# A change to a kernel

A Trainium2 kernel in Tile. Each change is traced through the code before it is run; then its result is given, and at the end why.

## The inputs

From the reference program:

~~~python
kernel_name = 'mk_metaformer_d1_conv_nchw256_00edd8'
~~~

The reference program's inputs, by name, type and shape:

~~~text
x: float32 [4, 256, 32, 32]
L0_conv_norm_w: float32 [256]
L0_conv_norm_b: float32 [256]
L0_conv_skip_scale: float32 [1]
L0_conv_m_inw: float32 [4, 256, 64]
L0_conv_m_convw: float32 [4, 128, 4]
L0_conv_m_convb: float32 [4, 128]
L0_conv_m_xpw: float32 [4, 36, 128]
L0_conv_m_dtw: float32 [4, 128, 4]
L0_conv_m_dtb: float32 [4, 128]
L0_conv_m_alog: float32 [4, 128, 16]
L0_conv_m_d: float32 [4, 128]
L0_conv_m_outw: float32 [4, 64, 128]
L0_conv_qdw_w: float32 [4, 64, 3]
L0_conv_qdw_b: float32 [4]
L0_conv_qpw_w: float32 [4, 4, 1]
L0_conv_qpw_b: float32 [4]
L0_conv_rdw_w: float32 [256, 1, 3]
L0_conv_rdw_b: float32 [256]
L0_conv_rpw_w: float32 [256, 256, 1]
L0_conv_rpw_b: float32 [256]
L0_conv_fdw_w: float32 [512, 1, 3]
L0_conv_fdw_b: float32 [512]
L0_conv_fpw_w: float32 [256, 512, 1]
L0_conv_fpw_b: float32 [256]
L0_conv_lc_w: float32 [256, 1, 3]
L0_conv_lc_b: float32 [256]
L0_conv_attn_inw: float32 [768, 256]
L0_conv_attn_inb: float32 [768]
L0_conv_attn_outw: float32 [256, 256]
L0_conv_attn_outb: float32 [256]
L0_conv_lgn_w: float32 [256]
L0_conv_lgn_b: float32 [256]
L0_conv_fc_w: float32 [256, 512]
L0_conv_fc_b: float32 [256]
L0_conv_dwc_w: float32 [256, 1, 3, 3]
L0_conv_dwc_b: float32 [256]
L0_conv_proj_w: float32 [256, 256]
L0_conv_proj_b: float32 [256]
L0_ffn_Wg: float32 [256, 8]
L0_ffn_bg: float32 [8]
L0_ffn_W1: float32 [8, 256, 1024]
L0_ffn_b1: float32 [8, 1024]
L0_ffn_W2: float32 [8, 1024, 256]
L0_ffn_b2: float32 [8, 256]
~~~

## The kernel

This version passes the check below. Parts that the changes do not touch are left out, as marked.

~~~python
from contextlib import ExitStack
import concourse.bass as bass
import concourse.tile as tile
from concourse import mybir
from concourse.bass import ds, ts
from concourse.masks import make_identity
from concourse._compat import with_exitstack
F32 = mybir.dt.float32
AF = mybir.ActivationFunctionType
ALU = mybir.AluOpType
AX = mybir.AxisListType
P = 128
C = 256
NC2 = C // P
HH = WW = 32
N = HH * WW
HALF = 512
NB, DM, DIN, DS, DTR, KC = 4, 64, 128, 16, 4, 4
NHEAD, HD = 8, 32
NE, DFF = 8, 1024
NHC = DFF // P
LEFT = KC - 1
_VECS = [
# ... lines 24 to 27 left out
    ("fdw_w", 12), ("lc_w", 6), ("dwc_w", 18), ("b1", NE * NHC),
]
_AT = {}
_ncol = 0
for _n, _k in _VECS:
    _AT[_n] = _ncol
# ... lines 34 to 41 left out
def kernel_body(ctx: ExitStack, tc: tile.TileContext, *args):
    nc = tc.nc
    B = args[0].shape[0]
    fpool = ctx.enter_context(tc.tile_pool(name="flag", bufs=1))
# ... lines 46 to 54 left out
def network(
    ctx: ExitStack,
    tc: tile.TileContext,
    x: bass.AP,
    vecs: bass.AP,
    inwT: bass.AP,
    xpwT: bass.AP,
    dtwT: bass.AP,
    moutT: bass.AP,
    qdwT: bass.AP,
    qpwT: bass.AP,
    rpwT: bass.AP,
    fpwT: bass.AP,
    wqkT: bass.AP,
    wvT: bass.AP,
    vbias: bass.AP,
    aoutT: bass.AP,
    fcT: bass.AP,
    projT: bass.AP,
    Wg: bass.AP,
    bg: bass.AP,
    W1: bass.AP,
    W2: bass.AP,
    b2: bass.AP,
    out: bass.AP,
    sums=None,
    bad=None,
):
    nc = tc.nc
# ... lines 84 to 90 stand in the diff
    XL = [dram.tile([P, NC2, N], F32, name=f"XL_{b}") for b in range(B)]
    XD = {b: dram.tile([P, NC2, N], F32, name=f"XD_{b}") for b in (2, 3) if b < B}
    V = cpool.tile([P, NCOL], F32, name="V")
    nc.scalar.dma_start(V, vecs)
    def col(name, i=0, rows=slice(0, P)):
        at = _AT[name] + i
        return V[rows, at : at + 1]
    ident = cpool.tile([P, P], F32, name="ident")
    make_identity(nc, ident)
    ones_mean = cpool.tile([P, P], F32, name="ones_mean")
    nc.gpsimd.memset(ones_mean, 1.0 / C)
    eps6 = cpool.tile([P, 1], F32, name="eps6")
    nc.gpsimd.memset(eps6, 1e-6)
    eps5 = cpool.tile([P, 1], F32, name="eps5")
    nc.gpsimd.memset(eps5, 1e-5)
    eps11 = cpool.tile([P, 1], F32, name="eps11")
    nc.gpsimd.memset(eps11, 1e-11)
    added = cpool.tile([P, 1], F32, name="added")
    nc.gpsimd.memset(added, ADDED)
# ... lines 110 to 116 stand in the diff
        name="act8", bufs=8
# ... lines 118 to 124 stand in the diff
        name="spread", bufs=4, space=bass.MemoryType.DRAM
    ) as spread:
        XN = {}
        def place_xn(b):
            xn = XN[b] = act8.tile([P, NC2, N + LEFT], F32, tag="a8", name=f"xn_{b}")
            nc.gpsimd.memset(xn[:, :, 0:LEFT], 0.0)
            for c in range(NC2):
                nc.sync.dma_start(xn[:, c, LEFT:], x[b, ts(c, P), :])
        place_xn(0)
        later = []
        def load(ap, name, eng=None):
            t = wp.tile(list(ap.shape), F32, name=name)
            if eng is None:
# ... lines 138 to 166 left out
        def later_weights():
# ... lines 168 to 175 left out
            for i in range(4):
                nc.sync.dma_start(qpwT_s[32 * i : 32 * i + NB, :], qpwT)
                if i % 2 == 0:
                    at = _AT["qdw_b"]
                    nc.sync.dma_start(qdw_b[32 * i : 32 * i + NB, :], vecs[0:NB, at : at + 1])
# ... lines 181 to 191 left out
            for i in range(4):
                at = _AT["qk_b"] + i // 2
                nc.sync.dma_start(
                    qk_b[ts(i, HD), :], vecs[ds(64 * (i % 2), HD), at : at + 8 : 2]
# ... lines 196 to 208 left out
            for m in range(NC2):
                for ci in range(NC2):
                    nc.tensor.transpose(
                        turned[:, ds(m * C + ci * P, P)], aoutT_s[:, ci, ts(m, P)], ident
                    )
            yield 1
            nc.vector.tensor_tensor(
                ob, obp[:, 0:NC2], V[:, _AT["attn_outb"] : _AT["attn_outb"] + NC2], ALU.add
# ... lines 217 to 227 left out
            nc.vector.tensor_tensor(
                prb, prp[:, 0:NC2], V[:, _AT["proj_b"] : _AT["proj_b"] + NC2], ALU.add
# ... lines 230 to 238 left out
            nc.vector.tensor_tensor(
                fcT_s, fcT_s, fcm.to_broadcast([P, 2 * NC2, C]), ALU.subtract
            )
            fbp = ps_tile("fbp")
            for c in range(NC2):
                nc.tensor.matmul(
                    fbp[:, 0:1], ones_mean, col("fc_b", c), start=(c == 0), stop=(c == NC2 - 1)
                )
            yield 1
            nc.vector.tensor_tensor(
                fcb, V[:, _AT["fc_b"] : _AT["fc_b"] + NC2], fbp[:, 0:1].to_broadcast([P, NC2]),
# ... lines 250 to 270 left out
        GD, GS = DIN // 32, DS // 4
        states = [ts(i, 32) for i in range(4)]
        quads = wp.tile([P, 32], F32, name="quads")
        nc.vector.tensor_reduce(quads, ident.rearrange("p (s g) -> p g s", s=4), AX.X, ALU.add)
        A = wp.tile([P, GD, NB, GS], F32, name="A")
# ... lines 276 to 279 left out
        al = act4.tile([P, GD, NB * DS], F32, tag="a4", name="al")
        logs = vecs[:, _AT["alog"] : _AT["alog"] + NB * DS]
# ... lines 282 to 285 left out
        def weights():
            for n in range(NB):
                diag = a2(f"diag_{n}").rearrange("p (k d) -> p k d", k=KC)
                at = _AT["convw"] + n * KC
                nc.vector.tensor_tensor(
                    diag, ident.rearrange("p (a d) -> p a d", a=1).to_broadcast([P, KC, P]),
                    V[:, at : at + KC].rearrange("p (k a) -> p k a", a=1).to_broadcast([P, KC, P]),
                    ALU.mult,
                )
                taps = ps(f"taps_{n}")
# ... lines 296 to 299 left out
                for i in range(2):
                    r = ts(i, DM)
                    nc.vector.tensor_tensor(
                        inwk[r, n], taps[r].rearrange("p (k d) -> p k d", k=KC)[:, ts(i, 2), :],
                        inuT_s[r, n].rearrange("p (a d) -> p a d", a=1).to_broadcast([DM, 2, DIN]),
                        ALU.mult,
                    )
            for n in range(NB):
                xp = ps(f"xpw_{n}")
                nc.tensor.transpose(xp[0:DTR, 0:P], xpwT_s[:, n, 0:DTR], ident)
# ... lines 310 to 312 left out
                wd = ps(f"wd_{n}")
                nc.tensor.matmul(wd[:, 0:P], xpw[:, 0:P], dtw_s[:, n, :], start=True, stop=True)
                nc.scalar.copy(wdt[:, n, :], wd[:, 0:P])
            for i, r in enumerate(states):
                nc.scalar.activation(
                    A[r].rearrange("p g n s -> p (g n s)"),
# ... lines 319 to 321 left out
                    AF.Exp,
                )
            yield 1
            nc.vector.tensor_scalar(A, A, -1.0, None, ALU.mult)
            nc.vector.tensor_scalar(skips, ident, col("skip"), None, ALU.mult)
            for n in range(NB):
                nc.vector.tensor_scalar(keeps[:, n, :], ident, col("dskip", n), None, ALU.mult)
        def ps(name):
            return psum.tile([P, HALF], F32, tag="ps", name=name)
        def a8(name, shape=(P, NC2, N)):
            return act8.tile(list(shape), F32, tag="a8", name=name)
        def a8_padded(name):
            t = act8.tile([P, NC2, N + 2], F32, tag="a8", name=name)
            nc.gpsimd.memset(t[:, :, 0:1], 0.0)
            nc.gpsimd.memset(t[:, :, N + 1 : N + 2], 0.0)
            return t
        def a4(name, shape=(P, N)):
            return act4.tile(list(shape), F32, tag="a4", name=name)
        def a2(name, rows=P):
            return act2.tile([rows, HALF], F32, tag="a2", name=name)
        def half(h):
            return ts(h, HALF)
# ... lines 344 to 348 left out
        def root(r, var, eps, scale=1.0):
            log_exp()
            nc.scalar.activation(r, var, AF.Ln, bias=eps, scale=scale)
            nc.scalar.activation(r, r, AF.Exp, scale=-0.5)
        def product(name, w, co, chunks, kept=None, at=0):
            out = ps(name)
            if kept is not None:
                nc.tensor.matmul(out, ident, kept, start=True, stop=False)
# ... lines 357 to 362 left out
        def column_mean(name, chunks):
            out = ps(name)
            for ci, chunk in enumerate(chunks):
                nc.tensor.matmul(
                    out, ones_mean, chunk, start=(ci == 0), stop=(ci == len(chunks) - 1)
# ... lines 368 to 378 left out
        def depthwise3(dst, c, src, c_src, w, wi, bias):
            nc.scalar.activation(
                dst[:, c, :], src[:, c_src, 0:N], AF.Identity, bias=bias, scale=col(w, 3 * wi)
            )
            yield 1
            for k in (1, 2):
                nc.vector.scalar_tensor_tensor(
                    dst[:, c, :], src[:, c_src, k : k + N], col(w, 3 * wi + k), dst[:, c, :],
# ... lines 387 to 389 left out
        def depthwise3_both(dst, src, w, bias):
            for k in range(3):
                for c in range(NC2):
                    if k == 0:
                        nc.vector.tensor_scalar(
                            dst[:, c, :], src[:, c, 0:N], col(w, 3 * c), col(bias, c),
                            ALU.mult, ALU.add,
                        )
                    else:
                        nc.vector.scalar_tensor_tensor(
                            dst[:, c, :], src[:, c, k : k + N], col(w, 3 * c + k), dst[:, c, :],
# ... lines 401 to 406 left out
        def first_normalised():
            xn = XN[0]
            def part(c, h):
                return xn[:, c, ds(LEFT + h * HALF, HALF)]
# ... lines 411 to 421 left out
            for h in range(2):
                root(r1[:, half(h)], var[h], eps6)
                root(r2[:, half(h)], var[h], eps11, scale=1.0 + 1e-5)
# ... lines 425 to 434 left out
        def normalised(b):
            place_xn(b)
            xn = XN[b]
            def part(c, h):
                return xn[:, c, ds(LEFT + h * HALF, HALF)]
# ... lines 440 to 448 left out
            for h in range(2):
# ... lines 450 to 457 left out
                root(r2[:, half(h)], var, eps11, scale=1.0 + 1e-5)
# ... lines 459 to 473 left out
        def own_taps(b, c, xl):
            xd = a4(f"taps_{b}_{c}")
            nc.scalar.activation(
                xd, xl, AF.Identity, bias=col("fdw_b", c), scale=col("fdw_w", 3 * c + 1)
            )
            yield 1
            for k, to, at in (
                (0, slice(1, N), slice(0, N - 1)), (2, slice(0, N - 1), slice(1, N)),
# ... lines 482 to 494 left out
        T = {}
        LEAD = 3
        NSTEP = GS * GD
        def where(n):
            return n // 2, slice((n % 2) * DM, (n % 2) * DM + DM)
        def stack_x(b, n, h):
# ... lines 501 to 503 left out
            for i in range(2):
                nc.sync.dma_start(
                    T[b, n, "xd"][ts(i, DM), half(h)],
                    XN[b][rows, c, ds(1 + 2 * i + h * HALF, HALF)],
                )
        def project_u(b, n, h):
            up = T[b, n, h, "up"] = ps(f"up_{b}_{n}_{h}")
            xd = T[b, n, "xd"]
            nc.tensor.matmul(up, inwk[:, n, 1, :], xd[:, half(h)], start=True, stop=False)
            if h == 0:
                nc.tensor.matmul(
                    up[:, 1:HALF], inwk[:, n, 0, :], xd[:, 0 : HALF - 1], start=False, stop=True
                )
            else:
                nc.tensor.matmul(
                    up, inwk[:, n, 0, :], xd[:, ds(HALF - 1, HALF)], start=False, stop=True
                )
        def project_z(b, n, h):
            c, rows = where(n)
            zp = T[b, n, h, "zp"] = ps(f"zp_{b}_{n}_{h}")
            nc.tensor.matmul(
                zp, inzT_s[rows, c, :], XN[b][rows, c, ds(LEFT + h * HALF, HALF)],
# ... lines 526 to 541 left out
        def project_dt(b, n, h):
            dtp = T[b, n, h, "dtp"] = ps(f"dtp_{b}_{n}_{h}")
# ... lines 544 to 546 left out
        def softplus(b, n, h):
            dtp = T[b, n, h, "dtp"]
            low = T[b, n, h, "low"] = a2(f"low_{b}_{n}_{h}")
            over = T[b, n, h, "over"] = a2(f"over_{b}_{n}_{h}")
            nc.scalar.activation(low, dtp, AF.Abs, bias=col("dtb", n))
            nc.scalar.activation(over, dtp, AF.Relu, bias=col("dtb", n))
            nc.scalar.activation(low, low, AF.Exp, scale=-1.0)
            nc.scalar.activation(low, low, AF.Ln, bias=one)
        def sum_dt(b, n, h, eng=nc.gpsimd):
            both = T[b, n, h, "dt"] = actd.tile([P, 2, HALF], F32, tag="dt", name=f"dt_{b}_{n}_{h}")
            eng.tensor_tensor(both[:, 0, :], T[b, n, h, "low"], T[b, n, h, "over"], ALU.add)
        def times_u(b, n, h, eng=nc.gpsimd):
            both = T[b, n, h, "dt"]
            eng.tensor_tensor(
# ... lines 561 to 571 stand in the diff
                nc.tensor.matmul(
                    cp[ts(h, 2 * DS)], xpwT_s[:, n, DTR:], T[b, n, "u"][:, half(h)],
                    start=True, stop=True,
                )
        def copy_c(b, n):
            c_rows = a2(f"c_{b}_{n}", 4 * DS)
            nc.scalar.copy(c_rows, T[b, n, "cp"][0 : 4 * DS])
            for h in range(2):
                cd = T[b, n, h, "cd"] = spread.tile(
                    [DS, HALF], F32, tag="cd", name=f"cd_{b}_{n}_{h}"
                )
                nc.sync.dma_start(cd, c_rows[ds(2 * DS * h + DS, DS), :])
        def spread_c(b, n, h, q):
            t = T[b, n, h, "cs", q] = actc.tile([P, HALF], F32, tag="cs", name=f"cs_{b}_{n}_{h}_{q}")
            for i, r in enumerate(states):
                s = 4 * q + i
                nc.sync.dma_start(t[r], T[b, n, h, "cd"][s : s + 1, :].to_broadcast([32, HALF]))
        def spread_b(b, n, h, q):
            bs = T[b, n, h, "bs", q] = ps(f"bs_{b}_{n}_{h}_{q}")
            for i, r in enumerate(states):
                s = DTR + 4 * q + i
                nc.tensor.matmul(
                    bs[r], xpwT_s[:, n, s : s + 1].to_broadcast([P, 32]),
                    T[b, n, "u"][:, half(h)], start=True, stop=True,
                )
        def decay(b, n, h, i):
# ... lines 598 to 613 stand in the diff
            hs = a2(f"hs_{b}_{n}_{h}_{i}")
            if h == 0 and i == 0:
                T[b, n, "last"] = small.tile([P, NSTEP], F32, tag="last", name=f"last_{b}_{n}", bufs=2)
            last = T[b, n, "last"][:, i : i + 1]
            nc.vector.tensor_tensor_scan(
                hs, T[b, n, h, "dA", i], dBu, 0.0 if h == 0 else last, ALU.mult, ALU.add
            )
            if h == 0:
                ends.append((last, hs[:, HALF - 1 : HALF]))
            if ends and (h == 1 or len(ends) > 2):
                nc.scalar.copy(*ends.pop(0))
            dA = T[b, n, h, "dA", i]
            nc.gpsimd.tensor_tensor(dA, hs, T[b, n, h, "cs", q], ALU.mult)
        def sums_of(b, n, h, q):
            if q == 0:
                T[b, n, h, "yp"] = ps(f"yp_{b}_{n}_{h}")
                nc.tensor.matmul(
                    T[b, n, h, "yp"], keeps[:, n, :], T[b, n, "u"][:, half(h)],
                    start=True, stop=False,
                )
            for g in range(GD):
                nc.tensor.matmul(
                    T[b, n, h, "yp"][ts(g, 32)], quads, T[b, n, h, "dA", q * GD + g],
                    start=False, stop=(q == GS - 1),
                )
        def gather(b, n, h):
            y, z = a2(f"y_{b}_{n}_{h}"), T[b, n, "z"][:, half(h)]
            nc.scalar.copy(y, T[b, n, h, "yp"])
            nc.gpsimd.tensor_tensor(z, y, z, ALU.mult)
        def project_out(b, n, h):
# ... lines 644 to 646 left out
            op = T[b, c, h, "op"] = ps(f"op_{b}_{c}_{h}")
            nc.tensor.matmul(
                op, skips, XN[b][:, c, ds(LEFT + h * HALF, HALF)], start=True, stop=False
# ... lines 650 to 655 left out
        def add_skip(b, n, h):
# ... lines 657 to 661 left out
            nc.scalar.copy(XM[b][:, c, ds(1 + h * HALF, HALF)], T[b, c, h, "op"])
        before = {
            1: [(sums_of, GS - 1)], 3: [(gather,)], 6: [(project_out,)], 8: [(add_skip,)],
        }
# ... lines 666 to 677 left out
        parts = [(b, n, h) for b in range(B) for n in range(NB) for h in range(2)]
        def first_part():
# ... lines 680 to 682 left out
            for h in range(2):
# ... lines 684 to 689 left out
                if h == 0:
# ... lines 691 to 694 left out
                    for g in range(GD):
# ... lines 696 to 707 left out
        def scan(at, i, stop):
            b, n, h = parts[at]
            q, g = divmod(i, GD)
            if g == 1 and q + 1 < GS:
                spread_b(b, n, h, q + 1)
            if at > 0:
                for what, *args in before.get(i, ()):
                    if parts[at - 1] not in finished:
                        what(*parts[at - 1], *args)
            if at + 1 < len(parts):
                for what, *args in behind.get(i, ()):
                    if what is not spread_b or not stop:
                        what(*parts[at + 1], *args)
            nb, nn = (b, n + 1) if n + 1 < NB else (b + 1, 0)
            if nb < B:
                for what, *args in group[h].get(i, ()):
                    what(nb, nn, *args)
            if g == 0 and q + 1 < GS:
                spread_c(b, n, h, q + 1)
            if g == 1 and q > 0:
                sums_of(b, n, h, q - 1)
            ahead = i + LEAD
            if ahead < NSTEP:
# ... lines 731 to 741 stand in the diff
            finished.add(part)
            sums_of(*part, GS - 1)
            yield 1
            gather(*part)
            yield 2
            project_out(*part)
            yield 1
            add_skip(*part)
            yield 1
        def resume(at):
            spread_b(*parts[at], 0)
            for i in range(LEAD):
                decay(*parts[at], i)
            inflow(*parts[at], 0)
        XM2 = {}
        def convolutions(b):
            beside = b < B - 1
            xl = XM2[b] = a8_padded(f"xl_{b}")
            nc.sync.dma_start(xl[:, :, 1 : N + 1], XL[b])
# ... lines 761 to 771 left out
            qd, qs = ps(f"qd_{b}"), a2(f"qs_{b}")
            for k in range(3):
                for i in range(4):
                    h, c = divmod(i, 2)
                    nc.tensor.matmul(
                        qd[ts(i, 32)], qdwT_s[:, ds((3 * c + k) * NB, 32)],
                        xm[:, c, ds(k + h * HALF, HALF)],
# ... lines 779 to 784 left out
            def gate(c):
                gp = []
                for h in range(2):
                    gp.append(ps(f"gp_{b}_{c}_{h}"))
# ... lines 789 to 805 left out
            def gating():
                yield from in_turn(range(NC2), gate, keep)
                for c in range(NC2):
                    nc.gpsimd.tensor_tensor(
                        xm[:, c, 1 : N + 1], gs[c], xm[:, c, 1 : N + 1], ALU.mult
# ... lines 811 to 814 left out
            def mixed(at, r):
                co, h = at
                inner = xl[:, co, ds(1 + h * HALF, HALF)]
# ... lines 818 to 823 left out
            def own(at, r):
                co, h = at
                nc.scalar.copy(xl[:, co, ds(1 + h * HALF, HALF)], r)
            side = in_turn(
                CO_H if beside else [], lambda at: product(
                    f"fx_{b}_{at[0]}_{at[1]}", fpwT_s, at[0],
                    [d[0][:, ci, half(at[1])] for ci in range(NC2)],
                    xl[:, at[0], ds(1 + at[1] * HALF, HALF)],
# ... lines 832 to 837 left out
            def residual(at, r):
                co, h = at
                inner = xm[:, co, ds(1 + h * HALF, HALF)]
# ... lines 841 to 847 left out
            gated = in_turn(
                CO_H, lambda at: product(
                    f"rp_{b}_{at[0]}_{at[1]}", rpwT_s, at[0],
                    [first[1][:, ci, half(at[1])] for ci in range(NC2)],
                    xm[:, at[0], ds(1 + at[1] * HALF, HALF)] if beside else None,
# ... lines 853 to 865 left out
            yield from in_turn(
                CO_H, lambda at: product(
# ... lines 868 to 872 left out
                    xl[:, at[0], ds(1 + at[1] * HALF, HALF)] if beside else None,
# ... lines 874 to 877 left out
        def largest(b, g, q, k):
            each = a2(f"each_{b}_{g}")[:, 0 : 8 * N // P].rearrange(
                "p (i t h) -> p i t h", i=4, h=2
            )
            for i in range(4):
                r = ts(i, HD)
                for qt in range(N // P):
                    for h in range(2):
                        sp = ps(f"sp_{b}_{g}_{i}_{qt}_{h}")
# ... lines 887 to 892 left out
            mneg = a2(f"mneg_{b}_{g}")[:, 0 : 4 * N // P].rearrange("p (i a) -> p i a", a=1)
# ... lines 894 to 896 left out
            tp = ps(f"mT_{b}_{g}")
            nc.tensor.transpose(tp[0 : 4 * N // P, 0:P], mneg.rearrange("p i a -> p (i a)"), ident)
            mT = a2(f"mT_{b}_{g}", 4 * N // P)[:, 0:P]
            nc.scalar.copy(mT, tp[0 : 4 * N // P, 0:P])
            rows = a4(f"mrow_{b}_{g}")
            for i in range(4):
                nc.sync.dma_start(
                    rows[HD * i : HD * i + 1, :].rearrange("a (t x) -> a t x", x=P),
                    mT[ts(i, N // P), :],
# ... lines 906 to 908 left out
        NK = N // P
        def prepared(b):
            xm2 = XM2[b]
            v8 = a8(f"v8_{b}").rearrange("p c (t x) -> p (c t) x", x=C)
            def values(t2):
                vp = ps(f"vp_{b}_{t2}")
# ... lines 915 to 921 left out
            yield from in_turn(
                range(NK // 2), values,
# ... lines 924 to 930 left out
            yield from in_turn(
                [(g, w, h) for g in range(2) for w in range(2) for h in range(2)],
                lambda at: product(
                    f"qkp_{b}_{at[0]}_{at[1]}_{at[2]}", wqkT_s[:, :, 2 * at[1] + at[0], :], 0,
                    [xm2[:, ci, ds(1 + at[2] * HALF, HALF)] for ci in range(NC2)],
                ),
                lambda at, r: nc.scalar.activation(
                    qk[at[0]][:, at[1], half(at[2])], r, AF.Identity,
                    bias=qk_b[:, 2 * at[1] + at[0] : 2 * at[1] + at[0] + 1],
                ),
            )
        def attention(b):
            v8, qk = QKV.pop(b)
            rows = [
                largest(b, g, qk[g][:, 0, :], qk[g][:, 1, :]) if shifted else None
                for g in range(2)
            ]
            yield 1
# ... lines 949 to 955 stand in the diff
                        sts[i], k[r, ts(kt, P)], q[r, half(h)], start=True, stop=not shifted
                    )
                    if shifted:
                        nc.tensor.matmul(
                            sts[i], ones[HD * i : HD * i + 1, :],
                            rows[g][HD * i : HD * i + 1, half(h)], start=False, stop=True,
                        )
                es = [a2(f"e_{b}_{g}_{h}_{kt}_{i}") for i in range(4)]
                for i in range(4):
                    ins = nc.scalar.activation(es[i], sts[i], AF.Exp, scale=1.0 / HD**0.5)
                T["exps"] = ins if b == B - 1 else None
                return es
            log_exp()
            ahead = logits(*steps[0])
            pairs, accs, ending = [], [None, None], []
            def sum_pair():
                kt, acc, es = pairs.pop()
                for i in range(4):
                    nc.tensor.matmul(
                        acc[ts(i, HD)], ones[:, 0:HD], es[i], start=(kt == 1), stop=(kt == NK - 1)
                    )
            def end_block(g, h, values, total):
# ... lines 978 to 980 left out
                if shifted:
                    nc.scalar.activation(low, low, AF.Exp, scale=-1.0)
                else:
                    nc.vector.tensor_reduce(sums[:, 0, at : at + 1], total, AX.X, ALU.max)
                    nc.scalar.activation(
                        low, low, AF.Exp, scale=-1.0, accum_out=sums[:, 1, at : at + 1]
                    )
                nc.vector.tensor_tensor(out, values, low, ALU.mult)
            for at, (g, h, kt) in enumerate(steps):
                es = ahead
                if pairs and (kt % 2 or at > len(steps) - 6):
                    sum_pair()
# ... lines 993 to 999 stand in the diff
                        start=(kt == 0), stop=(kt == NK - 1),
                    )
                if kt % 2 == 0:
                    first = es
                else:
                    for i in range(4):
                        nc.vector.tensor_tensor(first[i], first[i], es[i], ALU.add)
                    pairs.append((kt, accs[1], first))
                    if ending:
                        end_block(*ending.pop())
                if kt == NK - 1:
                    ending.append((g, h, *accs))
# ... lines 1012 to 1027 left out
        def inverse_deviation(name, xc, alone, quick=False):
# ... lines 1029 to 1034 left out
            if alone:
# ... lines 1036 to 1041 left out
                for h in range(2):
                    root(r[:, half(h)], var[h], eps5)
                yield 1
            elif quick:
                sq, var = [], []
                for at in range(6):
# ... lines 1048 to 1051 left out
                    if 4 <= at:
                        root(r[:, half(at - 4)], var[at - 4], eps5)
                    yield 1
            else:
                for h in range(2):
# ... lines 1057 to 1060 left out
                    root(r[:, half(h)], var, eps5)
# ... lines 1062 to 1066 left out
        def joined(b):
# ... lines 1068 to 1073 left out
            both = [xloc[:, ci, :] for ci in range(NC2)] + oT
            yield from in_turn(
                CO_H, lambda at: product(
                    f"fc_{b}_{at[0]}_{at[1]}", fcT_s, at[0],
                    [v[:, half(at[1])] for v in both],
# ... lines 1079 to 1086 left out
            for c in range(NC2):
                nc.scalar.activation(
                    xc[:, c, :], xc[:, c, :], AF.Gelu, bias=col("lgn_b", c), scale=col("lgn_w", c)
# ... lines 1090 to 1094 left out
        def around(b):
            xc = XC.pop(b)
            mv = small.tile([P, NC2, 2], F32, tag="mv", name=f"mv_{b}")
            for c in range(NC2):
                st = small.tile([P, 2, 6], F32, tag="bn", name=f"bn_{b}_{c}", bufs=2)
# ... lines 1100 to 1104 left out
            root(rs[:, :, 0:1], mv[:, :, 1:2], eps5)
# ... lines 1106 to 1126 left out
            for k in (0, 1, 2, 3, 5, 6, 7, 8):
                (to_i, at_i), (to_j, at_j) = (edge(d - 1) for d in divmod(k, 3))
# ... lines 1129 to 1181 left out
        def judged():
# ... lines 1183 to 1190 left out
            nc.tensor.matmul(any_[0:1, 0:1], ones_mean[:, 0:1], most, start=True, stop=True)
            yield 4
            nc.vector.tensor_scalar(bad, any_[0:1, 0:1], 0.0, None, ALU.is_gt)
        def tiles():
# ... lines 1195 to 1209 left out
                s = order[n][0]
                return experts.counted >= experts.image_of(s) and (s < rest or s in tables)
            def sent(n):
                return T.get(("sent", experts.image_of(order[n][0])))
            tables_of = set()
            def table(n):
                tables_of.add(n)
                s, i = order[n]
                if s < rest and i == 0:
                    tables[s] = experts.series(s, temp)
            def load(n):
                s, i = order[n]
                if n == 0:
# ... lines 1223 to 1232 stand in the diff
                s, i = order[n]
                xs[n] = act4.tile(
                    [P, len(experts.blocks(s)), experts.ROW], F32, tag="a4", name=f"xs_{n}"
                )
                experts.rows(s, i, tables[s], xs[n])
            def front(n):
                s, i = order[n]
                got[n] += experts.front(
                    n, s, i, tables[s], xs.pop(n),
                    act4.tile([P, NC2, experts.width(s)], F32, tag="a4", name=f"xT_{n}"),
                )
            def ahead(n, at):
                if experts.placed and wide not in tables:
# ... lines 1246 to 1261 left out
            for n in range(len(order)):
                while n not in got or len(got[n]) == 4:
                    ahead(n, NHC)
# ... lines 1265 to 1276 left out
                hs = [
                    act8.tile(
                        [P, NHC // pieces, experts.width(s)], F32, tag="a8", name=f"hs_{n}_{k}"
# ... lines 1280 to 1334 left out
        with tc.manual_schedule(engines=ALL):
# ... lines 1336 to 1339 left out
            for b in range(B):
                for p in range(PARTS):
                    at = b * PARTS + p
                    stop = b > 0 and p == PARTS // 2 - 1 or at == len(parts) - 1
# ... lines 1344 to 1349 left out
                    if at == len(parts) - 1:
                        start(tiles())
                    for i in range(NSTEP):
# ... lines 1353 to 1376 left out
            start(
                flagged(finish_part(len(parts) - 1), "whole", B - 1),
# ... lines 1379 to 1393 left out
            for b in range(SOON):
                experts.turn(b, a8(f"o_{b}"))
        experts.run(experts.tables, a8, a4, a2)
def queue_behind(tc, ins, other):
    tc.add_manual_dep(
        ins.ins, other.ins.name,
        mybir.DependencyInfo(mybir.DependencyClass.NoSync, mybir.DependencyReason.DATA),
        reason="order of one queue",
    )
class Experts:
    T = 256
    SERIES = (8, 8, 21, 8)
    WIDE = 3
# ... lines 1407 to 1415 stand in the diff
        NTOK = self.NTOK = B * N
        self.NTILE = max(NTOK * 2 // T + k - -(-k * (REST + 1) // T) for k in range(NE + 1))
        PITCH = self.PITCH = NTOK + T + P
        self.SPARE = NE * PITCH
        md = ctx.enter_context(
            tc.tile_pool(name="moe_dram", bufs=1, space=bass.MemoryType.DRAM)
        )
        self.XS = md.tile([self.SPARE + T + P, self.ROW], F32, name="XS")
        self.Y = md.tile([NTOK + P, C], F32, name="Y")
        m0 = self.m0 = ctx.enter_context(tc.tile_pool(name="moe0", bufs=1))
        blank = self.blank = m0.tile([P, 1, self.ROW], F32, name="blank")
        nc.gpsimd.memset(blank, 0.0)
        nc.gpsimd.iota(
# ... lines 1429 to 1436 left out
        nc.gpsimd.dma_start(Wg_s, Wg)
        bg_s = self.bg_s = m0.tile([P, NE], F32, name="bg_s")
        nc.gpsimd.dma_start(bg_s, bg.partition_broadcast(P))
        gm = psum.tile([P, HALF], F32, tag="ps", name="gm")
        for c in range(NC2):
            nc.tensor.matmul(
                gm[:, 0:NE], ones_mean, Wg_s[:, c, :], start=(c == 0), stop=(c == NC2 - 1)
# ... lines 1444 to 1458 left out
        self.before = m0.tile([P, P], F32, name="before")
# ... lines 1460 to 1477 left out
        self.apart = m0.tile([P, 1], F32, name="apart")
        self.blank_rows(self.SPARE)
    def blank_rows(self, at):
        n = self.T // P + 1
        ins = self.nc.scalar.dma_start(
            self.XS[ds(at, n * P), :].rearrange("(n p) c -> p n c", p=P),
            self.blank.to_broadcast([P, n, self.ROW]),
        )
        for other in self.sent + self.read:
            self.tc.declare_no_dep(ins.ins, other.ins, reason="no two share a row")
        self.sent.append(ins)
    def final_ends(self):
        nc, B = self.nc, self.B
# ... lines 1491 to 1503 left out
    def first_largest(self, logits, tagname, w1, eq, other=None):
# ... lines 1505 to 1509 left out
        at = w1()
# ... lines 1511 to 1520 left out
    def all_e(self, a):
        return a.to_broadcast([P, self.NT, NE])
# ... lines 1523 to 1526 left out
    def dispatch(self, b, X1, XR, root, log_exp, recent):
        nc, tc, psum, m0, NT = self.nc, self.tc, self.psum, self.m0, self.NT
        s1, s3, all_e = self.s1, self.s3, self.all_e
        def bank(name):
            return psum.tile([P, HALF], F32, tag="ps", name=name)
        mv = m0.tile([P, NT, 2], F32, tag="mv", name=f"mv_{b}")
        raw = {}
        for t2 in range(NT // 2 + 2):
# ... lines 1535 to 1539 left out
            if t2 < NT // 2:
                raw[t2] = bank(f"raw_{b}_{t2}")
                for t in range(2):
                    for c in range(NC2):
                        nc.tensor.transpose(
                            raw[t2][:, ds(t * C + c * P, P)], X1[:, c, ts(2 * t2 + t, P)],
                            self.ident,
                        )
            for t in (2 * t2 - 4, 2 * t2 - 3):
                if t >= 0:
                    st = m0.tile([P, 6], F32, tag="st", name=f"st_{b}_{t}", bufs=3)
# ... lines 1551 to 1553 left out
        nc.sync.dma_start(
            self.Y[ds(b * N, N), :].rearrange("(t p) c -> p t c", p=P), XR[:, :, 0:C]
        )
        gp = bank(f"gate_{b}")
        spare = iter(range(1, HALF // (NT * NE)))
# ... lines 1559 to 1563 left out
        def w1():
# ... lines 1565 to 1577 left out
        root(r, mv[:, :, 1:2], self.eps5)
# ... lines 1579 to 1583 left out
        nc.vector.tensor_tensor(
            lg, lg, self.bg_s.rearrange("p (a e) -> p a e", a=1).to_broadcast([P, NT, NE]),
# ... lines 1586 to 1591 left out
        m_1, oh1, at1 = self.first_largest(lg, "1", w1, eq)
# ... lines 1593 to 1595 left out
        m_2, oh2, at2 = self.first_largest(lg2, "2", w1, eq, at1)
# ... lines 1597 to 1603 left out
        W = NT * NE
# ... lines 1605 to 1607 left out
        nc.scalar.activation(ex, ex, AF.Exp)
        for t in range(NT):
            if beside:
                nc.scalar.activation(
                    XR[:, t, 0:C], XR[:, t, 0:C], AF.Identity, bias=mr[:, t, :], scale=r[:, t, :]
# ... lines 1613 to 1621 left out
        nc.gpsimd.iota(
            XR[:, :, C : C + 1], [[P, NT], [0, 1]], base=b * N, channel_multiplier=1,
# ... lines 1624 to 1652 left out
        to = m0.tile([P, 2, NT], mybir.dt.int32, tag="to", name=f"to_{b}", bufs=2)
# ... lines 1654 to 1663 left out
        apart = self.apart
        for j in range(2):
            for t in range(NT):
                nc.gpsimd.memset(apart, 0.0)
                ins = nc.gpsimd.indirect_dma_start(
                    out=self.XS[:, :],
                    out_offset=bass.IndirectOffsetOnAxis(ap=to[:, j, t : t + 1], axis=0),
                    in_=XR[:, t, :], in_offset=None,
                )
                for other in self.sent + self.read:
                    tc.declare_no_dep(ins.ins, other.ins, reason="no two share a row")
# ... lines 1675 to 1685 left out
    def blocks(self, s):
        W = self.width(s)
# ... lines 1688 to 1715 left out
    def tiles_of(self, temp, name, rows, steps):
        nc, K = self.nc, self.NTOK // self.T
        nc.vector.tensor_tensor(steps, rows.to_broadcast([P, NE, K]), steps, ALU.is_gt)
# ... lines 1719 to 1721 left out
    def table(self, temp, keep, name, n, ntile, which, done=None, kinds=NE):
# ... lines 1723 to 1731 left out
        nc.vector.tensor_tensor(past, which, ends.to_broadcast(S), ALU.is_ge)
        inside = temp(f"inside_{name}", S)
        nc.vector.tensor_tensor(inside, which, starts.to_broadcast(S), ALU.is_ge)
# ... lines 1735 to 1744 left out
        nc.vector.tensor_tensor(which, which, starts.to_broadcast(S), ALU.subtract)
        if done is not None:
            nc.vector.tensor_tensor(which, which, done.to_broadcast(S), ALU.add)
# ... lines 1748 to 1750 left out
        for k in range(0, kinds, NE):
            nc.vector.tensor_tensor(
                which[:, :, k : k + NE], which[:, :, k : k + NE],
                self.region[:, 0:1, :].to_broadcast([P, n, NE]), ALU.add,
# ... lines 1755 to 1778 left out
    def wide_series(self, temp):
        nc, s, B = self.nc, self.WIDE, self.B
# ... lines 1781 to 1789 left out
        some = temp("some", S)
# ... lines 1791 to 1805 left out
        nc.vector.tensor_tensor(fits, fits, room.to_broadcast(S), ALU.is_le)
# ... lines 1807 to 1810 left out
        table, _, ends = self.table(temp, self.kept, s, n, need, which, whole)
# ... lines 1812 to 1823 left out
    def series(self, s, temp):
        if s == self.WIDE:
            return self.wide_series(temp)
        nc, T, n = self.nc, self.T, self.SERIES[s]
        b = self.image_of(s) + 1
        before = sum(self.SERIES[:s])
        steps, which = self.numbers.pop(s)
        if s == self.WIDE - 1:
            assert before + n == self.NTILE
            both, done = (temp(f"{k}_two", [P, 1, 2 * NE]) for k in ("left", "done"))
            first, second = both[:, :, 0:NE], both[:, :, NE : 2 * NE]
# ... lines 1835 to 1840 left out
            table, _, ends = self.table(temp, self.kept, s, n, both, which, done, 2 * NE)
# ... lines 1842 to 1854 left out
        assert (before + n) * T <= 2 * N * b - NE * (T - 1)
# ... lines 1856 to 1871 left out
    def run(self, tables, a8, a4, a2):
# ... lines 1873 to 1878 left out
        def late_tile(s, i):
            j, W = f"{s}_{i}", self.width(s)
            nt, pieces = len(self.blocks(s)), 2 if s == self.WIDE else 1
            w1 = a8(f"w1_{j}")[:, :, 0:DFF]
            w2 = a8(f"w2_{j}").rearrange("p c (k x) -> p (c k) x", x=C)
            got = self.load(s, i, tables[s], [w1], [w2], a2(f"b2_{j}")[:, 0:C])
# ... lines 1885 to 1887 left out
            for _ in self.tile(
                j, s, got, [a8(f"hs_{j}_{k}", [P, NHC // pieces, W]) for k in range(pieces)],
# ... lines 1890 to 1907 left out
        nc, tc, T = self.nc, self.tc, self.width(s)
# ... lines 1909 to 1933 left out
    def load(self, s, i, table, w1, w2, b2_s):
# ... lines 1935 to 1940 left out
        W1 = self.W1[ds(e, 1)].rearrange("a (c p) f -> p (a c) f", p=P)
        W2 = self.W2[ds(e, 1)].rearrange("a (k p) c -> p (a k) c", p=P)
        if len(w1) == 1:
            nc.sync.dma_start(w1[0], W1)
        else:
            for c, v in enumerate(w1):
                nc.sync.dma_start(v, W1[:, c, :])
        for k, v in enumerate(w2):
            nc.sync.dma_start(v, W2[:, ts(k, NHC // len(w2)), :])
        nc.sync.dma_start(b2_s, self.b2[ds(e, 1), :].partition_broadcast(P))
        b1_s = self.m0.tile([P, 1, NHC], F32, tag="b1", name=f"b1_{s}_{i}", bufs=2)
        nc.sync.dma_start(b1_s, self.b1.rearrange("p (e k) -> p e k", e=NE)[:, ds(e, 1), :])
        if len(w1) == 1:
            return [lambda c, k: w1[0][:, c, ts(k, P)], lambda k: w2[0][:, k, :], b2_s, b1_s]
        half = NHC // 2
        return [
            lambda c, k: w1[c][:, ts(k, P)], lambda k: w2[k // half][:, k % half, :], b2_s, b1_s,
        ]
    def front(self, j, s, i, table, xs, xT):
        nc, psum, m0, W = self.nc, self.psum, self.m0, self.width(s)
        blocks = self.blocks(s)
        nt = len(blocks)
        expert, _ = table
        each = NC2 if NC2 * W <= HALF else 1
        for c0 in range(0, NC2, each):
            xp = psum.tile([P, HALF], F32, tag="ps", name=f"xp_{j}_{c0}")
            for t, n in blocks:
                for c in range(each):
                    nc.tensor.transpose(
                        xp[:, ds(c * W + t * P, n)], xs[0:n, t, ts(c0 + c, P)],
                        self.ident[0:n, 0:n],
# ... lines 1972 to 1975 left out
        late = m0.tile([P, 3, 1], F32, tag="late", name=f"late_{j}", bufs=2)[:, 0:nt]
        wgt = m0.tile([P, 3, 1], F32, tag="wgt", name=f"wgt_{j}", bufs=4)[:, 0:nt]
        dest = m0.tile([P, 3, 1], mybir.dt.int32, tag="dest", name=f"dest_{j}", bufs=4)[:, 0:nt]
# ... lines 1979 to 1993 left out
    def tile(self, j, s, got, hs, ys, apart=False):
        nc, psum, m0, W = self.nc, self.psum, self.m0, self.width(s)
        w1, w2, b2_s, b1_s, xT, wgt, dest = got
        blocks = self.blocks(s)
        each, piece = max(1, HALF // W), NHC // len(hs)
        def hidden(k):
            return hs[k // piece][:, k % piece, :]
        for k0 in range(0, NHC, each):
            hp = psum.tile([P, each, W], F32, tag="ps", name=f"h_{j}_{k0}")
            for i in range(each):
                for c in range(NC2):
                    nc.tensor.matmul(
                        hp[:, i, :], w1(c, k0 + i), xT[:, c, :], start=(c == 0), stop=(c == NC2 - 1)
# ... lines 2007 to 2015 left out
                ys[0:n, t, :], ys[0:n, t, :], wgt[0:n, t, :], None, ALU.mult
            )
        def add(t, n):
            if t:
                nc.gpsimd.memset(self.apart, 0.0)
            ins = nc.gpsimd.indirect_dma_start(
                out=self.Y[:, :],
                out_offset=bass.IndirectOffsetOnAxis(ap=dest[0:n, t, :], axis=0),
                in_=ys[0:n, t, :], in_offset=None, compute_op=ALU.add,
            )
            for other in added:
                self.tc.declare_no_dep(ins.ins, other.ins, reason="no two share a row")
# ... lines 2028 to 2035 stand in the diff
                    yp[ts(k % parts, n), ts(t % 2, C)], hidden(k)[:, ds(t * P, n)], w2(k),
                    start=(k < parts), stop=(k >= NHC - parts),
                )
                if k % 4 == 3:
                    yield
            if parts > 1:
                other = m0.tile([REST, C], F32, tag="other", name=f"other_{j}", bufs=1)
                nc.scalar.copy(other, yp[n:P, 0:C])
                nc.vector.tensor_tensor(other, other, b2_s[0:n], ALU.add)
                nc.vector.tensor_tensor(ys[0:n, t], yp[0:n, 0:C], other, ALU.add)
            elif apart:
                nc.vector.tensor_tensor(ys[:, t], yp[:, ts(t % 2, C)], b2_s, ALU.add)
                weigh(t, n)
                add(t, n)
            elif t % 2 or t == len(blocks) - 1:
                t0 = t - t % 2
                some = t + 1 - t0
                nc.vector.tensor_tensor(
                    ys[:, t0 : t + 1], yp[:, 0 : some * C].rearrange("p (t c) -> p t c", t=some),
                    b2_s.rearrange("p (a c) -> p a c", a=1).to_broadcast([P, some, C]), ALU.add,
                )
        if not apart:
# ... lines 2058 to 2062 left out
    def fetch(self, b, y):
        NT = self.NT
        y = self.fetched[b] = y.rearrange("p c (t x) -> p (c t) x", x=C)
        for h in range(2):
            self.nc.sync.dma_start(
                y[:, ts(h, NT // 2), :],
                self.Y[ds(b * N + h * HALF, HALF), :].rearrange("(t p) c -> p t c", p=P),
            )
    def turn(self, b, o):
        nc, NT = self.nc, self.NT
        y = self.fetched.pop(b)
        for h in range(2):
            for c in range(NC2):
                op = self.psum.tile([P, HALF], F32, tag="ps", name=f"op_{b}_{c}_{h}")
                for t in range(NT // 2):
                    nc.tensor.transpose(
                        op[:, ts(t, P)], y[:, h * (NT // 2) + t, ts(c, P)], self.ident
                    )
                if c:
                    nc.scalar.copy(o[:, c, ts(h, HALF)], op)
                else:
                    nc.vector.tensor_copy(o[:, c, ts(h, HALF)], op)
            nc.scalar.dma_start(
                self.out[b].rearrange("(c p) n -> p c n", p=P)[:, :, ts(h, HALF)],
                o[:, :, ts(h, HALF)],
            )
def _layout(inp):
# ... lines 2090 to 2119 left out
    cols.update(
# ... lines 2121 to 2125 left out
        dwc_w=taps(g["dwc_w"]), b1=g["ffn_b1"].reshape(NE * NHC, P).T,
    )
    x = g["x"]
    return {
        "x": x.reshape(x.shape[0], C, N),
        "vecs": np.concatenate([cols[k] for k, _ in _VECS], axis=1),
# ... lines 2132 to 2145 left out
        "Wg": g["ffn_Wg"].reshape(2, P, NE).transpose(1, 0, 2),
        "bg": g["ffn_bg"][None],
        "W1": g["ffn_W1"],
        "W2": g["ffn_W2"],
        "b2": g["ffn_b2"],
    }
def kernel(**inputs):
# ... lines 2153 to 2167 left out
    args.append(nc.dram_tensor("out_0_dram", (shape[0], C, N), F32, kind="ExternalOutput").ap())
# ... lines 2169 to 2172 left out
~~~

## The check

Each version is built for the chip and then run in the instruction-level simulator with its race detector on. The run must end, and the outputs must be finite and agree with the reference within bounds. A version can fail by a data race, a semaphore race, a deadlock, NaN or inf, wrong values, a read of memory that it has not written, or a refusal by the build. The simulator fills memory that was never written with NaN and refuses most reads of bytes that still belong to an earlier tile. Tile gives a tile its slot at its first write; tiles of one tag take their slots in the order in which the code first writes them, while other ready work may be reordered; a deadlock over slots is found when the kernel is built. The race detector takes semaphore waits and drains, with what follows from them, as order. Queue order serves between TensorE's matmuls and transposes, except in the row-tile case below; on another engine it does not order a compute instruction's write after an earlier compute instruction's read, whatever the distance. It also counts as data races, when nothing orders them, two engines on one PSUM bank and 32-partition quadrant, reads included; two matmuls from different row tiles of one tiling mode into one bank and quadrant; and two Pool instructions in which different Q7 cores both read or both write the same 16 partitions, the cores being counted from each operand's start partition. A wait on an engine's compute instruction covers its earlier compute instructions. Most reads of SBUF or PSUM bytes last written under another tensor's name are refused, padding included.

## Change 1, to the kernel above

~~~diff
--- before.py
+++ after.py
@@ -84,7 +84,13 @@
     shifted = sums is None
     B = x.shape[0]
     cpool = ctx.enter_context(tc.tile_pool(name="consts", bufs=1))
-    psum = ctx.enter_context(tc.tile_pool(name="psum", bufs=8, space=bass.MemoryType.PSUM))
+    psum = ctx.enter_context(tc.tile_pool(name="psum", bufs=6, space=bass.MemoryType.PSUM))
+    wide_psum = ctx.enter_context(
+        tc.tile_pool(name="psum_wide", bufs=1, space=bass.MemoryType.PSUM)
+    )
+    def two_banks(name):
+        t = wide_psum.tile([P, 2, HALF], F32, tag="two", name=name)
+        return t
     def ps_tile(name):
         return psum.tile([P, HALF], F32, tag="ps", name=name)
     dram = ctx.enter_context(tc.tile_pool(name="x1_dram", bufs=1, space=bass.MemoryType.DRAM))
@@ -110,7 +116,7 @@
     one = cpool.tile([P, 1], F32, name="one")
     nc.gpsimd.memset(one, 1.0)
     experts = Experts(
-        ctx, tc, psum, B, vecs[:, _AT["b1"] : _AT["b1"] + NE * NHC], ident, eps5, ones_mean, Wg, bg,
+        ctx, tc, psum, two_banks, B, vecs[:, _AT["b1"] : _AT["b1"] + NE * NHC], ident, eps5, ones_mean, Wg, bg,
         W1, W2, b2, out,
     )
     with tc.tile_pool(name="w_conv", bufs=1) as wp, tc.tile_pool(
@@ -118,7 +124,7 @@
     ) as act8, tc.tile_pool(name="act4", bufs=8) as act4, tc.tile_pool(
         name="act2", bufs=16
     ) as act2, tc.tile_pool(name="steps", bufs=2) as actd, tc.tile_pool(
-        name="steps4", bufs=6
+        name="steps4", bufs=3
     ) as acts, tc.tile_pool(name="rows", bufs=3) as actc, tc.tile_pool(
         name="small", bufs=1
     ) as small, tc.tile_pool(
@@ -561,11 +567,14 @@
                 both[:, 1, :], both[:, 0, :], T[b, n, "u"][:, half(h)], ALU.mult
             )
         def spread_dt(b, n, h, g):
-            t = T[b, n, h, "dts", g] = acts.tile(
-                [P, 2, HALF], F32, tag="dts", name=f"dts_{b}_{n}_{h}_{g}"
-            )
+            k, at = divmod(g, 2)
+            if at == 0:
+                T[b, n, h, "dts", k] = acts.tile(
+                    [P, 2, 2, HALF], F32, tag="dts", name=f"dts_{b}_{n}_{h}_{k}"
+                )
+            t = T[b, n, h, "dts", k]
             for r in states:
-                nc.sync.dma_start(t[r], T[b, n, h, "dt"][ts(g, 32)])
+                nc.sync.dma_start(t[r, at], T[b, n, h, "dt"][ts(g, 32)])
         def project_c(b, n):
             cp = T[b, n, "cp"] = ps(f"cp_{b}_{n}")
             for h in range(2):
@@ -598,16 +607,20 @@
             q, g = divmod(i, GD)
             dA = T[b, n, h, "dA", i] = a2(f"dA_{b}_{n}_{h}_{i}")
             nc.scalar.activation(
-                dA, T[b, n, h, "dts", g][:, 0, :], AF.Exp, scale=A[:, g, n, q : q + 1]
+                dA, T[b, n, h, "dts", g // 2][:, g % 2, 0, :], AF.Exp,
+                scale=A[:, g, n, q : q + 1],
             )
         ends = []
         def inflow(b, n, h, i):
             q, g = divmod(i, GD)
-            dBu = T[b, n, h, "bs", q] if g == GD - 1 else ps(f"dBu_{b}_{n}_{h}_{i}")
-            T[b, n, h, "dBu", i] = dBu
+            dBu = two_banks(f"dBu_{b}_{n}_{h}_{i}")
             nc.vector.tensor_tensor(
-                dBu, T[b, n, h, "dts", g][:, 1, :], T[b, n, h, "bs", q], ALU.mult
-            )
+                dBu, T[b, n, h, "dts", g // 2][:, :, 1, :],
+                T[b, n, h, "bs", q].rearrange("p (a t) -> p a t", a=1)
+                .to_broadcast([P, 2, HALF]), ALU.mult,
+            )
+            for k in range(2):
+                T[b, n, h, "dBu", i + k] = dBu[:, k, :]
         def step(b, n, h, i):
             q, g = divmod(i, GD)
             dBu = T.pop((b, n, h, "dBu", i))
@@ -731,11 +744,11 @@
                 decay(b, n, h, ahead)
             elif at + 1 < len(parts) and not stop:
                 decay(*parts[at + 1], ahead - NSTEP)
-            if i + 1 < NSTEP:
+            step(b, n, h, i)
+            if i % 2 and i + 1 < NSTEP:
                 inflow(b, n, h, i + 1)
-            elif at + 1 < len(parts) and not stop:
+            elif i % 2 and at + 1 < len(parts) and not stop:
                 inflow(*parts[at + 1], 0)
-            step(b, n, h, i)
         finished = set()
         def finish_part(at):
             part = parts[at]
@@ -949,7 +962,11 @@
             steps = [(g, h, kt) for g in range(2) for h in range(2) for kt in range(NK)]
             def logits(g, h, kt):
                 q, k = qk[g][:, 0, :], qk[g][:, 1, :]
-                sts = [ps(f"st_{b}_{g}_{h}_{kt}_{i}") for i in range(4)]
+                sts = []
+                if h and 2 <= kt < NK - 2 * g:
+                    both = two_banks(f"st_{b}_{g}_{h}_{kt}")
+                    sts = [both[:, i, :] for i in range(2)]
+                sts += [ps(f"st_{b}_{g}_{h}_{kt}_{i}") for i in range(len(sts), 4)]
                 for i in range(4):
                     r = ts(i, HD)
                     nc.tensor.matmul(
@@ -993,7 +1010,11 @@
                 if at + 1 < len(steps):
                     ahead = logits(*steps[at + 1])
                 if kt == 0:
-                    accs = [ps(f"av_{b}_{g}_{h}_{w}") for w in range(2)]
+                    if h:
+                        accs = [ps(f"av_{b}_{g}_{h}_{w}") for w in range(2)]
+                    else:
+                        both = two_banks(f"av_{b}_{g}_{h}")
+                        accs = [both[:, w, :] for w in range(2)]
                 for i in range(4):
                     nc.tensor.matmul(
                         accs[0][ts(i, HD)], v8[:, kt, ts(4 * g + i, HD)], es[i],
@@ -1223,10 +1244,14 @@
                     w1 = [a8("w1_0")[:, :, 0:DFF]]
                     w2 = [a8("w2_0").rearrange("p c (k x) -> p (c k) x", x=C)]
                 else:
-                    w = [
-                        acts.tile([P, N], F32, tag="dts", name=f"w_{n}_{k}") for k in range(3)
-                    ] + [actd.tile([P, N], F32, tag="dt", name=f"w_{n}_3")]
-                    w1, w2 = w[0:2], [v.rearrange("p (k c) -> p k c", c=C) for v in w[2:4]]
+                    def pair(k):
+                        t = acts.tile([P, 2, N], F32, tag="dts", name=f"w_{n}_{k}")
+                        return [t[:, i, :] for i in range(2)]
+                    w1 = pair(0)
+                    w2 = pair(1) if n % 2 else [
+                        actd.tile([P, N], F32, tag="dt", name=f"w_{n}_{k}") for k in (2, 3)
+                    ]
+                    w2 = [v.rearrange("p (k c) -> p k c", c=C) for v in w2]
                 b2_s = actc.tile([P, C], F32, tag="cs", name=f"b2_{n}") if n else a2("b2_0")[:, 0:C]
                 got[n] = experts.load(s, i, tables[s], w1, w2, b2_s)
             def rows(n):
@@ -1407,9 +1432,10 @@
     NT = N // P
     ROW = C + 4
     XR = [P, NT, ROW]
-    def __init__(self, ctx, tc, psum, B, b1, ident, eps5, ones_mean, Wg, bg, W1, W2, b2, out):
+    def __init__(self, ctx, tc, psum, two_banks, B, b1, ident, eps5, ones_mean, Wg, bg, W1, W2, b2, out):
         nc = self.nc = tc.nc
         self.tc, self.psum, self.b1, self.ident, self.eps5 = tc, psum, b1, ident, eps5
+        self.two_banks = two_banks
         self.W1, self.W2, self.b2, self.out = W1, W2, b2, out
         self.B = B
         T, NT = self.T, self.NT
@@ -2028,8 +2054,9 @@
             self.follow(ins, self.added, "a row may be added to by both")
             added.append(ins)
         for t, n in blocks:
-            if t % 2 == 0 or apart:
-                yp = psum.tile([P, HALF], F32, tag="ps", name=f"y_{j}_{t}")
+            if t == 0:
+                both = self.two_banks(f"y_{j}")
+            yp = both[:, t if apart else t // 2, :]
             parts = P // n
             for k in range(NHC):
                 nc.tensor.matmul(
~~~

### Trace

1. The hunks in the diff's order.
 - Pool `psum` goes from 8 to 6 banks; new pool `psum_wide` has one slot, tag `two`, [P, 2, 512] F32.
 - `Experts` is given `two_banks`.
 - Pool `steps4` goes from 6 to 3 slots.
 - `spread_dt` puts two groups g into one tile [P, 2, 2, HALF].
 - `decay` indexes that pair; `inflow` handles two steps in one instruction, with output in tag `two`.
 - `scan` calls `step` first and `inflow` after odd i only.
 - `logits` takes two of its four banks from `two` for h = 1, `2 <= kt < NK - 2 * g`.
 - `accs` come from `two` for h = 0.
 - Expert weights use pairs in tag `dts`.
 - The expert output `yp` becomes one bank of a `two` tile.

2. Space. PSUM holds 8 banks of 2 KiB per partition. Six `ps` slots take 6; one `two` slot of 2 x 512 x 4 = 4096 bytes takes 2. The sum is 8, which fits exactly. `steps4` held 6 x 4096 bytes and now holds 3 x 8192, so there is no SBUF growth. `pair(k)` asks for [P, 2, 1024] F32 = 8192 bytes, the same size.

3. Does `inflow` have legal operands? One input is SBUF, `dts[:, :, 1, :]` = [P, 2, 512]; the other is `bs` in PSUM, broadcast to the same shape. That is one PSUM tensor input, within the Trainium skill's PSUM rule that a VectorE instruction may take at most one. The output is F32, a 4-byte dtype. The one-bank limit stated there is for a matmul output, and this is a VectorE write. The operand stands.

4. Are both halves of a pair written before `inflow` reads them? NSTEP is 16 and GD is 4. At i = 15 `inflow(next, 0)` reads g = 0 and 1. `decay(next, 1)` was traced at i = 14 and reads g = 1, so the read needs nothing newer. At i = 1 `inflow(2)` reads g = 2 and 3; `decay(3)` was traced at i = 0. Middle trip, i = 5: `inflow(6)` reads g = 2 and 3 of the same part, long since loaded. The lines of `first_part` that order these calls are left out. In `scan` the bytes are there.

5. The `two` slot in the scan. i = 0: `step(0)`. i = 1: `step(1)`, then `inflow(2)` writes the next tile. Both readers of pair (0, 1) precede the next first write. i = 13: `step(13)`, then `inflow(14)`. i = 15: `step(15)`, then the next part's `inflow(0)`. When `stop` holds, nothing follows, and where a next part remains `resume` issues `inflow(0)`. One slot is enough for a scan alone.

6. Slots of `dts` in the scan. The next part's pair 0 takes the third slot, and its pair 1 waits for the current pair 0. That pair is last used by `decay(13)` at i = 10 and `inflow(12)` at i = 11. Formerly g = 2 waited on `inflow(12)`, also at i = 11. The request is no later than before.

7. Does the attention fit its banks and its one `two` slot? Trace with NK = 8. For g = 0, h = 0 the two accumulators live in `two`, named `av_b_0_0`, and four logits banks come from `ps`. At kt = 7, `ending.append((g, h, *accs))` keeps these accumulators for later. Next is g = 0, h = 1, kt = 0. `logits(0, 1, 1)` uses four `ps` banks, since 2 <= 1 is false, and the new `accs` take two more. That makes 6, with `av_b_0_0` still in `two`.

8. Now the iteration kt = 1 of h = 1, in code order:
 - `sum_pair()` issues the last matmuls into the old `accs[1]`.
 - `ahead = logits(*steps[at + 1])` is called with (0, 1, 2). There `if h and 2 <= kt < NK - 2 * g` is 2 <= 2 < 8, so it is true. `two_banks("st_b_0_1_2")` asks for the only slot.
 - The matmuls write `both[:, 0, :]` and `both[:, 1, :]`, then four `AF.Exp` activations read `sts`.
 - Only after that, in the `else` branch of `kt % 2 == 0`, does `if ending: end_block(*ending.pop())` run.
 So the new tile's first write is traced before the last readers of `av_b_0_0`.

9. Does that close a cycle? `end_block` ends with `nc.vector.tensor_tensor(out, values, low, ALU.mult)`, where `values` is bank 0 of `av_b_0_0`. It needs `low`, made by `nc.scalar.activation(low, low, AF.Exp, scale=-1.0)` on ScalarE. That activation stands behind the four exponentials of kt = 2 in ScalarE's code order. The first exponential needs the kt = 2 matmul into `both[:, 0, :]`. The matmul needs the `two` slot, released only after VectorE has read `values`. The chain is matmul, slot, `values` read, `low`, earlier exponential, matmul: a closed cycle. The Trainium skill gives ScalarE a strict FIFO queue, so ScalarE cannot pass the exponential at run time.

10. Could the scheduler lift `end_block` over the exponentials? The kernel runs in `with tc.manual_schedule(engines=ALL):`, whose name and argument suggest that every engine keeps code order. The lines that start `attention` are left out, so whether it lies in that block is not shown. If ready work may be moved, the final matmuls of both accumulators are already issued; whether `low` could then be computed early is the doubt. In the code before the change, old accumulators 2 + new accumulators 2 + logits 4 = 8 banks, so no such request ever met a live holder.

11. The same pattern recurs for g = 1: at h = 1, kt = 1, `logits(1, 1, 2)` asks for the slot with 2 <= 2 < 6, while `av_b_1_0` awaits `end_block`. The other direction is sound: `av_b_1_0` at kt = 0 comes after the exponentials of (0, 1, 7).

12. Expert output. `yp = both[:, t if apart else t // 2, :]`: for three blocks t // 2 is at most 1. With `apart` and two blocks t is at most 1. Whether `apart` ever meets three blocks is not printed. `y_j` is held across `yield` in the k loop, and `tiles()` is started at the last part. If another generator asked for `two` in between, its writer would stand ahead of the rest of `y_j`. The interleaving lines are left out, so this stays a second risk of the same kind.

13. Bank conflicts. Logits of the four row tiles still go to four different banks, `both[:, 0]`, `both[:, 1]` and two of `ps`. The accumulators use separate banks too. Nothing here puts two row tiles into one bank.

14. Weighing. Steps 2 to 6 and 13 close. Step 9 is a slot cycle under code order, met in the first attention block to reach h = 1; step 12 adds possible further ones. The doubt is whether the builder reorders ScalarE's work around it. The forecast is a deadlock over the single `two` slot, found at build.

Verdict before the run: it deadlocks (chance of passing: 33 in 100).

### Result

The version deadlocked.

~~~text
DeadlockException: Deadlock detected!
Tile st_0_0_1_2_3498 (needed by I-3501, InstMatmult from kernel.py::972) is waiting for a slot of tag 'two' of pool 'psum_wide' (bufs=1); all of that tag's slots are held by av_0_0_0_3257.
If the tiles on a line above must be live at the same time, raise bufs= for their tag or give some of them another tag.
  line 2196, in kernel: with _tile.TileContext(nc) as tc:
~~~

## Trying a fix

Steps 8 and 9 found it: I-3501 is the matmul into `st_0_0_1_2`, and `av_0_0_0` holds the only `two` slot. Both g share the guard `2 <= kt`. The first wide logits must be requested after `end_block`, which is traced at kt = 1, hence from kt = 3.

~~~diff
--- before.py
+++ after.py
@@ -964,5 +964,5 @@
                 q, k = qk[g][:, 0, :], qk[g][:, 1, :]
                 sts = []
-                if h and 2 <= kt < NK - 2 * g:
+                if h and 3 <= kt < NK - 2 * g:
                     both = two_banks(f"st_{b}_{g}_{h}_{kt}")
                     sts = [both[:, i, :] for i in range(2)]
~~~

Logits of kt = 2 now take four `ps` banks beside two new accumulators, exactly six, and the four of kt = 1 are already read by exponentials traced earlier. The kt = 3 request follows `end_block`, for both g. Any other `ps` tile held there would be a seventh, but the old peak of eight left no room either. The larger risk is `y_j`, held across yields, if `tiles()` runs between scan steps or attention steps that also want `two`. Chance of passing: 66 in 100.

The patched version passed the check.

The run confirms that the wide logits may first be requested after `end_block`; the patched version was not run on a chip. The patch cures the fault and keeps the single `two` slot. It gives up the wide pair at kt = 2, so h = 1 uses it for kt = 3 to 7 at g = 0 and 3 to 5 at g = 1. Issuing `end_block` before `logits` is another place to mend, untried. The feared clash over `y_j` did not stop this build, but no run tested that hunk alone.

## Why change 1 failed

The rule is that with one slot, all accessors of the old tile must be able to finish before the next tile's first write, so none of them may wait on that write, be it for data or behind other work in its engine's order. It follows from the slot rule stated under the check, since the slot goes to the next tile at that write and passes on only when the old tile is finished with. Before the change, eight `ps` slots protected these lines: two old accumulators, two new ones and four logits banks fitted together.

On a chip. The build stops while the instructions are being ordered, so no program exists and nothing reaches a chip.

The trace in hindsight. The forecast was right. Steps 8 and 9 decided it and hold.

Step 10's doubt, whether the scheduler could lift `end_block` ahead, is settled for this build: it did not. That step rested on left-out lines about where `attention` starts, and step 12 on unseen interleaving of `tiles()`. Step 12's second risk, `y_j` held across `yield`, stands unchanged in the patched version, which passed, so it is not a fault under this check. Step 11's repeat for g = 1 was not seen by itself, because the message names g = 0; the repair removes it too, since kt = 2 no longer qualifies.

To carry over. When a tile moves to a tag with a single slot, find the last reader of each holder, deferred ones such as a queued `end_block` included, and check that it is issued before the code that first writes the next tile of that tag, or, if it is issued later, that neither its inputs nor its place in its engine's order makes it wait for that write.
